# A change to a kernel

A Trainium2 kernel in Tile. Each change is traced through the code before it is run; then its result is given, and at the end why.

## The reference

~~~python
import numpy as np
import jax
import jax.numpy as jnp
def _softmax(x, axis=-1):
    return jax.nn.softmax(x, axis=axis)
def _gelu(x):
    return jax.nn.gelu(x, approximate=True)
def _silu(x):
    return jax.nn.silu(x)
def _sigmoid(x):
    return jax.nn.sigmoid(x)
def _layernorm(x, axis=-1, eps=1e-5):
    m = jnp.mean(x, axis=axis, keepdims=True)
    v = jnp.var(x, axis=axis, keepdims=True)
    return (x - m) / jnp.sqrt(v + eps)
def _scatter_add(tgt, idx, src, axis=0):
    return tgt.at[idx].add(src)
def _segment_sum(src, seg, n):
    return jax.ops.segment_sum(src, seg, n)
kernel_name = 'mk_adj_preln_d2_adj_512_cae5a0'
def setup_inputs(seed: int = 0):
    np.random.seed(seed)
    _w = jnp.asarray
    def _rec_inputs():
        import jax
        import jax.numpy as jnp
        _gk = jax.random.key(seed)
        x = -0.0002928 + 1 * jax.random.normal(jax.random.fold_in(_gk, 1), (4096, 512), jnp.float32)
        _w = (1.0 + jnp.arange(4096, dtype=jnp.float32)) ** -0.5
        _w = _w / _w.mean()
        _pij = jnp.clip(0.000976562 * _w[:, None] * _w[None, :], 0.0, 1.0)
        _a = jax.random.uniform(jax.random.fold_in(_gk, 2), (4096, 4096)) < _pij
        _af = _a.astype(jnp.float32)
        adj = _af
        return x, adj
    x, adj = _rec_inputs()
    def _L0_gnn_setup():
        import jax, jax.numpy as jnp
        import numpy as np
        N = 8192
        D_IN = 512
        D_OUT = 512
        NEG_BIG = -9000000000000000.0
        key = jax.random.key(seed)
        kx, ka, kw, kb, kn, ke = jax.random.split(key, 6)
        x = jax.random.normal(kx, (N, D_IN), dtype=jnp.float32)
        adj = (jax.random.uniform(ka, (N, N)) > 0.9).astype(jnp.float32)
        stdv = 1.0 / np.sqrt(D_OUT)
        weight = jax.random.uniform(kw, (D_IN, D_OUT), minval=-stdv, maxval=stdv, dtype=jnp.float32)
        bias = jax.random.uniform(kb, (D_OUT,), minval=-stdv, maxval=stdv, dtype=jnp.float32)
        node_w = jax.random.uniform(kn, (D_IN, 1), minval=-1.0, maxval=1.0, dtype=jnp.float32)
        stdv_e = 1.0 / np.sqrt(D_IN)
        edge_w = jax.random.uniform(ke, (D_IN, D_IN), minval=-stdv_e, maxval=stdv_e, dtype=jnp.float32)
        return {'x': x, 'adj': adj, 'weight': weight, 'bias': bias, 'node_w': node_w, 'edge_w': edge_w}
    _L0_gnn_all = _L0_gnn_setup()
    _L0_gnn_in = {k: v for k, v in _L0_gnn_all.items() if k in ('weight', 'bias', 'node_w', 'edge_w', )}
    del _L0_gnn_all
    def _L1_gnn_setup():
        import jax, jax.numpy as jnp
        import numpy as np
        N, IN_DIM, H, D = (4096, 512, 8, 64)
        NEG = -1000000000.0
        key = jax.random.key(seed)
        k1, k2, k3, k4, k5, k6 = jax.random.split(key, 6)
        data = jax.random.normal(k1, (N, IN_DIM), dtype=jnp.float32)
        r = jax.random.uniform(k2, (N, N), dtype=jnp.float32)
        connectivity = jnp.where(r < 0.05, 0.0, NEG).astype(jnp.float32)
        lim_w = float(np.sqrt(6.0 / (IN_DIM + H * D)))
        W = jax.random.uniform(k3, (H * D, IN_DIM), jnp.float32, -lim_w, lim_w)
        b = jnp.zeros((H * D,), jnp.float32)
        lim_p = float(np.sqrt(6.0 / (H * D + 1)))
        src_proj = jax.random.uniform(k4, (1, H, D), jnp.float32, -lim_p, lim_p)
        trg_proj = jax.random.uniform(k5, (1, H, D), jnp.float32, -lim_p, lim_p)
        return {'data': data, 'connectivity': connectivity, 'W': W, 'b': b, 'src_proj': src_proj, 'trg_proj': trg_proj}
    _L1_gnn_all = _L1_gnn_setup()
    _L1_gnn_in = {k: v for k, v in _L1_gnn_all.items() if k in ('W', 'b', 'src_proj', 'trg_proj', )}
    del _L1_gnn_all
    return {
        "x": x,
        "adj": adj,
        "L0_gnn_weight": _L0_gnn_in["weight"],
        "L0_gnn_bias": _L0_gnn_in["bias"],
        "L0_gnn_node_w": _L0_gnn_in["node_w"],
        "L0_gnn_edge_w": _L0_gnn_in["edge_w"],
        "L1_gnn_W": _L1_gnn_in["W"],
        "L1_gnn_b": _L1_gnn_in["b"],
        "L1_gnn_src_proj": _L1_gnn_in["src_proj"],
        "L1_gnn_trg_proj": _L1_gnn_in["trg_proj"],
    }
def reference(x, adj, L0_gnn_weight, L0_gnn_bias, L0_gnn_node_w, L0_gnn_edge_w, L1_gnn_W, L1_gnn_b, L1_gnn_src_proj, L1_gnn_trg_proj):
    import jax
    import jax.numpy as jnp
    def _L0_gnn_ref(x, adj, weight, bias, node_w, edge_w):
        import jax, jax.numpy as jnp
        import numpy as np
        N = 8192
        D_IN = 512
        D_OUT = 512
        NEG_BIG = -9000000000000000.0
        node_att = jax.nn.softmax(x @ node_w, axis=0)
        h = x @ edge_w
        e = h @ h.T
        e = jnp.where(adj > 0, e, NEG_BIG)
        edge_att = jax.nn.softmax(e, axis=1)
        combined_att = node_att * edge_att
        support = x @ weight
        output = adj * combined_att @ support
        return output + bias
    def _L1_gnn_ref(data, connectivity, W, b, src_proj, trg_proj):
        import jax, jax.numpy as jnp
        import numpy as np
        N, IN_DIM, H, D = (4096, 512, 8, 64)
        NEG = -1000000000.0
        data1 = (data @ W.T + b).reshape(N, H, D)
        src = jnp.einsum('nhd,xhd->nh', data1, src_proj)
        trg = jnp.einsum('nhd,xhd->nh', data1, trg_proj)
        e = src.T[:, :, None] + trg.T[:, None, :]
        e = jnp.where(e >= 0, e, 0.01 * e)
        e = e + connectivity[None, :, :]
        scores = jax.nn.softmax(e, axis=-1)
        out = jnp.einsum('hnm,hmd->hnd', scores, data1.transpose(1, 0, 2))
        out = out.transpose(1, 0, 2).reshape(N, H * D)
        return out
    h = jnp.maximum(_layernorm(x, axis=-1), 0.0)
    x = x + _L0_gnn_ref(h, adj, L0_gnn_weight, L0_gnn_bias, L0_gnn_node_w, L0_gnn_edge_w)
    h = jnp.maximum(_layernorm(x, axis=-1), 0.0)
    x = x + _L1_gnn_ref(h, adj, L1_gnn_W, L1_gnn_b, L1_gnn_src_proj, L1_gnn_trg_proj)
    return x
~~~

## The kernel

This version passes the check below.

~~~python
from contextlib import ExitStack
import concourse.bass as bass
import concourse.tile as tile
from concourse import bass_isa, mybir
from concourse._compat import with_exitstack
from concourse.masks import make_identity
FP = mybir.dt.float32
AF = mybir.ActivationFunctionType
ALU = mybir.AluOpType
AX = mybir.AxisListType
PSUM = bass.MemoryType.PSUM
DRAM = bass.MemoryType.DRAM
P = 128
NEG_BIG = -9000000000000000.0
LOWEST = -3.0e38
EPS = 1e-5
SLOPE = 0.01
def row_bcast(ap, n, offset=0):
    return bass.AP(tensor=ap.tensor, offset=ap.offset + offset, ap=[[0, P], [1, n]])
@with_exitstack
def kernel_body(
    ctx: ExitStack,
    tc: tile.TileContext,
    x: bass.AP,
    adj: bass.AP,
    adj_t: bass.AP,
    weight: bass.AP,
    bias: bass.AP,
    node_w: bass.AP,
    edge_w: bass.AP,
    w1t: bass.AP,
    b1: bass.AP,
    src_proj: bass.AP,
    trg_proj: bass.AP,
    out: bass.AP,
):
    nc = tc.nc
    N, F = x.shape
    H, D = 8, 64
    HG, WL = 4, 1024
    WT = WL // P
    NT = N // P
    KC = F // P
    BL = 512
    NB = N // BL
    TB = BL // P
    const = ctx.enter_context(tc.tile_pool(name="const", bufs=1))
    dram = ctx.enter_context(tc.tile_pool(name="dram", bufs=1, space=DRAM))
    ident = const.tile([P, P], FP, name="ident")
    make_identity(nc, ident)
    eps = const.tile([P, 1], FP, name="eps")
    nc.vector.memset(eps, EPS)
    x1 = dram.tile([N, F], FP, name="x1")
    z_d = dram.tile([H * NT, P], FP, name="z_d")
    e_d = dram.tile([N, N], FP, name="e_d")
    mx_d = [dram.tile([TB, P], FP, name=f"mx_d{b}") for b in range(NB)]
    xb_d = dram.tile([N, F], FP, name="xb_d")
    big = ctx.enter_context(tc.tile_pool(name="l0", bufs=1))
    sup = big.tile([P, NT, F], FP, name="sup")
    na = big.tile([P, NT], FP, name="na")
    s_n = big.tile([P, H, NT], FP, name="s_n")
    t_m = big.tile([P, H, NT], FP, name="t_m")
    ones = big.tile([P, 1], FP, name="ones")
    nc.vector.memset(ones, 1.0)
    l0 = ExitStack()
    mid = l0.enter_context(tc.tile_pool(name="mid", bufs=1))
    rm = mid.tile([P, NT, NB], FP, name="rm")
    acc_z = mid.tile([P, BL], FP, name="acc_z")
    mb_0 = mid.tile([P, BL], FP, name="mb_0")
    first = ExitStack()
    hep = first.enter_context(tc.tile_pool(name="het", bufs=1))
    he_t = [hep.tile([P, KC, BL], FP, name=f"he_t{b}") for b in range(NB)]
    with tc.tile_pool(name="w0", bufs=1) as wp, tc.tile_pool(name="a0", bufs=2) as ap_, tc.tile_pool(
        name="a0s", bufs=8
    ) as sp, tc.tile_pool(name="a0p", bufs=2, space=PSUM) as pp, tc.manual_schedule():
        we = wp.tile([P, KC, F], FP, name="we")
        ws = wp.tile([P, KC, F], FP, name="ws")
        nw_b = wp.tile([P, F], FP, name="nw_b")
        nw = wp.tile([P, KC], FP, name="nw")
        bias_b = wp.tile([P, F], FP, name="bias_b")
        nc.sync.dma_start(nw, node_w)
        nc.scalar.dma_start(ws, weight.rearrange("(k p) f -> p k f", p=P))
        nc.scalar.dma_start(we, edge_w.rearrange("(k p) f -> p k f", p=P))
        nc.scalar.dma_start(bias_b, row_bcast(bias, F))
        pw = pp.tile([P, KC, P], FP, name="pt")
        for k in range(KC):
            nc.tensor.matmul(pw[:, k, :], nw[:, k:k + 1].to_broadcast([P, P]), ident, start=True, stop=True)
        nc.vector.tensor_copy(nw_b.rearrange("p (k q) -> p k q", k=KC), pw)
        lg = wp.tile([P, NT], FP, name="lg")
        xts, mvs, sds, hs, hts = {}, {}, {}, {}, {}
        def fetch(t):
            xts[t] = sp.tile([P, F], FP, name="xt")
            nc.sync.dma_start(xts[t], x[t * P:(t + 1) * P, :])
        def stats(t):
            st = sp.tile([P, 6], FP, name="st")
            nc.vector.bn_stats(st, xts[t])
            mvs[t] = sp.tile([P, 2], FP, name="mv")
            nc.vector.bn_aggr(mvs[t], st)
            sds[t] = sp.tile([P, 1], FP, name="sd")
            nc.scalar.activation(sds[t], mvs[t][:, 1:2], AF.Sqrt, bias=eps)
        def norm(t):
            rs = sp.tile([P, 1], FP, name="rs")
            nc.vector.reciprocal(rs, sds.pop(t))
            mr = sp.tile([P, 1], FP, name="mr")
            nc.vector.scalar_tensor_tensor(mr, mvs.pop(t)[:, 0:1], -1.0, rs, op0=ALU.mult, op1=ALU.mult)
            hs[t] = sp.tile([P, F], FP, name="h", bufs=5)
            nc.scalar.activation(hs[t], xts[t], AF.Relu, bias=mr, scale=rs)
        def turn(t):
            b, j = divmod(t, TB)
            if j == 0:
                hts[b] = ap_.tile([P, KC, BL], FP, name="h_t")
            h = hs.pop(t)
            pt = pp.tile([P, KC, P], FP, name="pt")
            for k in range(KC):
                nc.tensor.transpose(pt[:, k, :], h[:, k * P:(k + 1) * P], ident)
            hw = sp.tile([P, F], FP, name="hw", bufs=2)
            nc.vector.tensor_tensor_reduce(hw, h, nw_b, 1.0, 0.0, ALU.mult, ALU.add, lg[:, t:t + 1])
            nc.vector.tensor_copy(hts[b][:, :, j * P:(j + 1) * P], pt)
            xb = sp.tile([P, F], FP, name="xb", bufs=1)
            nc.gpsimd.tensor_tensor(xb, xts.pop(t), bias_b, ALU.add)
            nc.gpsimd.dma_start(xb_d[t * P:(t + 1) * P, :], xb)
        def support(t):
            b, j = divmod(t, TB)
            ps = pp.tile([P, F], FP, name="ps")
            for k in range(KC):
                nc.tensor.matmul(ps, hts[b][:, k, j * P:(j + 1) * P], ws[:, k, :],
                                 start=(k == 0), stop=(k == KC - 1))
            nc.vector.tensor_copy(sup[:, t, :], ps)
        def edges(b, d):
            pe = pp.tile([P, BL], FP, name="pe")
            for k in range(KC):
                nc.tensor.matmul(pe, we[:, k, d * P:(d + 1) * P], hts[b][:, k, :],
                                 start=(k == 0), stop=(k == KC - 1))
            nc.scalar.copy(he_t[b][:, d, :], pe)
        done = {fetch: 0, stats: 0, norm: 0}
        def upto(f, t):
            while done[f] < min(t + 1, NT):
                f(done[f])
                done[f] += 1
        def step(t):
            if t < NT:
                ahead = 0 if t < TB else 3
                for u in range(t, t + ahead + 1):
                    upto(fetch, u + 4)
                    upto(stats, u)
                    upto(norm, u)
                    upto(stats, u + 1)
                turn(t)
        for t in range(TB):
            step(t)
            if t > 0:
                support(t - 1)
        support(TB - 1)
        for b in range(NB):
            for j in range(TB):
                edges(b, j)
                step((b + 1) * TB + j)
            if b + 1 < NB:
                for j in range(TB):
                    support((b + 1) * TB + j)
        m1 = sp.tile([P, 1], FP, name="m1")
        nc.vector.tensor_reduce(m1, lg, AX.X, ALU.max)
        m2 = sp.tile([P, 1], FP, name="m2")
        nc.gpsimd.partition_all_reduce(m2, m1, P, bass_isa.ReduceOp.max)
        m3 = sp.tile([P, 1], FP, name="m3")
        nc.vector.tensor_scalar(m3, m2, -1.0, None, ALU.mult)
        s1 = sp.tile([P, 1], FP, name="s1")
        nc.scalar.activation(na, lg, AF.Exp, bias=m3, accum_out=s1)
        s2 = sp.tile([P, 1], FP, name="s2")
        nc.gpsimd.partition_all_reduce(s2, s1, P, bass_isa.ReduceOp.add)
        s3 = sp.tile([P, 1], FP, name="s3")
        nc.vector.reciprocal(s3, s2)
        nc.vector.tensor_scalar(na, na, s3, None, ALU.mult)
    def maxima(i, acc, psum, pool):
        mx = pool.tile([P, TB], FP, name="mx")
        nc.vector.tensor_reduce(mx, rm[:, i * TB:(i + 1) * TB, i:NB], AX.X, ALU.max)
        pc = psum.tile([P, TB, P], FP, name="pt")
        for j in range(TB):
            nc.tensor.transpose(pc[:, j, :], acc[:, j * P:(j + 1) * P], ident)
        cm = pool.tile([P, TB], FP, name="cm")
        nc.vector.tensor_reduce(cm, pc, AX.X, ALU.max)
        nc.vector.tensor_tensor(mx, mx, cm, ALU.max)
        yield
        pm = psum.tile([P, BL], FP, name="pt")
        nc.tensor.transpose(pm[:TB, 0:P], mx, ident)
        ms = pool.tile([TB, P], FP, name="ms")
        nc.vector.tensor_copy(ms, pm[:TB, 0:P])
        nc.gpsimd.dma_start(mx_d[i], ms)
    with tc.tile_pool(name="mx", bufs=1) as mxp, tc.tile_pool(name="b_a", bufs=6) as adjp, tc.tile_pool(
        name="b_e", bufs=4
    ) as esp, tc.tile_pool(name="b_m", bufs=2) as mkp, tc.tile_pool(name="b_s", bufs=2) as sp, tc.tile_pool(
        name="b_p", bufs=6, space=PSUM
    ) as p_e, tc.tile_pool(name="b_x", bufs=2, space=PSUM) as p_x, tc.manual_schedule():
        accs = [mxp.tile([P, BL], FP, name=f"acc{b}") for b in range(NB - 1)] + [acc_z]
        items = [(i, j, t) for i in range(NB) for j in range(i, NB) for t in range(i * TB, (i + 1) * TB)]
        loaded, masks = {}, {}
        def parts(i, j, t):
            w = (j + 1) * BL - t * P if j == i else BL
            return w, (j + 1) * BL - w, P if j == i else 0
        def load(i, j, t):
            w, lo, sk = parts(i, j, t)
            rows = slice(t * P, (t + 1) * P)
            ar = adjp.tile([P, BL], FP, name="ar")
            nc.sync.dma_start(ar[:, :w], adj[rows, lo:lo + w])
            ac = None
            if w > sk:
                ac = adjp.tile([P, BL], FP, name="ac")
                nc.sync.dma_start(ac[:, sk:w], adj_t[rows, lo + sk:lo + w])
            loaded[i, j, t] = ar, ac
        def mask(i, j, t):
            w, lo, sk = parts(i, j, t)
            ar, ac = loaded.pop((i, j, t))
            mk = mkp.tile([P, BL], FP, name="mk")
            nc.vector.tensor_scalar(mk[:, :w], ar[:, :w], 0.0, NEG_BIG, ALU.is_le, ALU.mult)
            mc = None
            if ac is not None:
                mc = mkp.tile([P, BL], FP, name="mc")
                nc.vector.tensor_scalar(mc[:, sk:w], ac[:, sk:w], 0.0, NEG_BIG, ALU.is_le, ALU.mult)
            masks[i, j, t] = mk, mc
        def scores(i, j, t):
            w, lo, sk = parts(i, j, t)
            mk, mc = masks.pop((i, j, t))
            pe = p_e.tile([P, BL], FP, name="pe")
            for k in range(KC):
                nc.tensor.matmul(pe[:, :w], he_t[i][:, k, (t % TB) * P:(t % TB + 1) * P], he_t[j][:, k, BL - w:],
                                 start=(k == 0), stop=(k == KC - 1))
            es = esp.tile([P, BL], FP, name="es")
            nc.scalar.copy(es[:, :w], pe[:, :w])
            nc.gpsimd.dma_start(e_d[t * P:(t + 1) * P, lo:lo + w], es[:, :w])
            nc.vector.tensor_tensor_reduce(mk[:, :w], pe[:, :w], mk[:, :w], 1.0, NEG_BIG, ALU.add, ALU.max,
                                           rm[:, t, j:j + 1])
            if mc is not None:
                acc = accs[j][:, BL - w + sk:]
                if t == 0:
                    nc.vector.tensor_tensor(acc, pe[:, sk:w], mc[:, sk:w], ALU.add)
                else:
                    nc.vector.tensor_tensor(mc[:, sk:w], pe[:, sk:w], mc[:, sk:w], ALU.add)
                    nc.vector.tensor_tensor(acc, acc, mc[:, sk:w], ALU.max)
        nc.vector.memset(accs[0][:, 0:P], LOWEST)
        ends = {}
        for n in range(-6, len(items)):
            for f, ahead in ((load, 6), (mask, 1), (scores, 0)):
                if 0 <= n + ahead < len(items):
                    f(*items[n + ahead])
            if n >= 0:
                i, j, t = items[n]
                if j == NB - 1 and t % TB == TB - 1 and i < NB - 1:
                    ends[n + 2] = ends[n + 3] = maxima(i, accs[i], p_x, sp)
                next(ends.get(n, iter(())), None)
                if (i, j) == (1, 1) and t % TB == TB - 1:
                    nc.sync.dma_start(mb_0, row_bcast(mx_d[0], BL))
    first.close()
    with tc.tile_pool(name="c_a", bufs=11) as adjp, tc.tile_pool(name="c_b", bufs=4) as ebp, tc.tile_pool(
        name="c_e", bufs=9
    ) as etp, tc.tile_pool(name="c_w", bufs=3) as wkp, tc.tile_pool(name="c_t", bufs=3) as atp, tc.tile_pool(
        name="c_m", bufs=2
    ) as mxp, tc.tile_pool(name="c_o", bufs=4) as iop, tc.tile_pool(name="c_s", bufs=2) as sp, tc.tile_pool(
        name="c_p", bufs=1, space=PSUM
    ) as p_o, tc.tile_pool(name="c_q", bufs=3, space=PSUM) as p_t, tc.tile_pool(
        name="c_r", bufs=1, space=PSUM
    ) as p_r, tc.manual_schedule():
        steps = [(b, m) for b in range(NB) for m in range(NT)]
        blk = {}
        src, aj, ex, at = {}, {}, {}, {}
        def rows_of(m):
            return slice(m * P, (m + 1) * P)
        def load(b, m):
            cols = slice(b * BL, (b + 1) * BL)
            if m == 0:
                mb = mxp.tile([P, BL], FP, name="mb") if b else mb_0
                if b:
                    nc.gpsimd.dma_start(mb, row_bcast(mx_d[b], BL))
                blk[b] = [mb, None, None, None]
            if m // TB == b:
                if m % TB == 0:
                    eb = ebp.tile([P, TB, BL], FP, name="eb")
                    for i in range(TB):
                        q = (m + i) * P
                        nc.sync.dma_start(eb[:, i, i * P:], e_d[q:q + P, q:(b + 1) * BL])
                        src[b, m + i] = eb
            elif m // TB < b:
                et = etp.tile([P, BL], FP, name="et")
                nc.sync.dma_start(et, e_d[rows_of(m), cols])
                src[b, m] = et
            elif m % TB == 0:
                eb = ebp.tile([P, TB, BL], FP, name="eb")
                nc.sync.dma_start(eb, e_d[cols, m * P:m * P + BL].rearrange("(j p) f -> p j f", p=P))
                for i in range(TB):
                    src[b, m + i] = eb
            a = adjp.tile([P, BL], FP, name="a")
            nc.sync.dma_start(a, adj_t[rows_of(m), cols])
            aj[b, m] = a
        def turn(b, m):
            i = m % TB
            n = TB if m // TB > b else i if m // TB == b else 0
            eb = src[b, m]
            parts = []
            if n > 0:
                pt = p_t.tile([P, BL], FP, name="pt")
                for j in range(n):
                    nc.tensor.transpose(pt[:, j * P:(j + 1) * P], eb[:, j, i * P:(i + 1) * P], ident)
                parts.append((slice(0, n * P), pt))
            if n < TB:
                parts.append((slice(n * P, BL), eb[:, i, :] if m // TB == b else eb))
            src[b, m] = parts
        def exps(b, m):
            mk = wkp.tile([P, BL], FP, name="mk")
            nc.vector.tensor_scalar(mk, aj[b, m], 0.0, NEG_BIG, ALU.is_le, ALU.mult)
            d = wkp.tile([P, BL], FP, name="d")
            for cs, part in src.pop((b, m)):
                nc.vector.tensor_tensor(d[:, cs], part[:, cs], blk[b][0][:, cs], ALU.subtract)
            nc.vector.tensor_tensor(d, d, mk, ALU.add)
            e = wkp.tile([P, BL], FP, name="ex")
            nc.scalar.activation(e, d, AF.Exp)
            ex[b, m] = e
        def weigh(b, m):
            e = ex[b, m]
            w = atp.tile([P, BL], FP, name="at")
            nc.vector.tensor_tensor(w, e, aj.pop((b, m)), ALU.mult)
            at[b, m] = w
            if m == 0:
                return
            if m == 1:
                racc = mxp.tile([P, BL], FP, name="racc")
                blk[b][1] = racc
                nc.gpsimd.tensor_tensor(racc, ex.pop((b, 0)), e, ALU.add)
            else:
                racc = blk[b][1]
                nc.gpsimd.tensor_tensor(racc, racc, e, ALU.add)
            del ex[b, m]
        def gather(b, m):
            if m == 0:
                blk[b][2] = [p_o.tile([P, F], FP, name=f"po{j}") for j in range(TB)]
                blk[b][3] = []
            if m == TB * 2:
                for j in range(TB):
                    xt = iop.tile([P, F], FP, name="xt")
                    nc.sync.dma_start(xt, xb_d[rows_of(b * TB + j), :])
                    blk[b][3].append(xt)
            mb, racc, po, xts = blk[b]
            last = m == NT - 1
            if last:
                rs = p_r.tile([P, TB], FP, name="rs")
                for j in range(TB):
                    nc.tensor.matmul(rs[:, j:j + 1], racc[:, j * P:(j + 1) * P], ones, start=True, stop=True)
            w = at.pop((b, m))
            for j in range(TB):
                nc.tensor.matmul(po[j], w[:, j * P:(j + 1) * P], sup[:, m, :], start=(m == 0), stop=last)
            if last:
                for j in range(TB):
                    oc = iop.tile([P, F], FP, name="oc")
                    if b < NB - 1:
                        nc.scalar.copy(oc, po[j])
                    left.append((b * TB + j, oc if b < NB - 1 else po[j], oc, rs if j == 0 else None, xts[j]))
        left, scale = [], {}
        def finish():
            t, acc, oc, rs, xt = left.pop(0)
            b, j = divmod(t, TB)
            if j == 0:
                sc = sp.tile([P, TB], FP, name="sc")
                nc.vector.reciprocal(sc, rs)
                nc.vector.tensor_tensor(sc, sc, na[:, b * TB:(b + 1) * TB], ALU.mult)
                scale[b] = sc
            nc.vector.scalar_tensor_tensor(oc, acc, scale[b][:, j:j + 1], xt, op0=ALU.mult, op1=ALU.add)
            nc.gpsimd.dma_start(x1[rows_of(t), :], oc)
        wt = {}
        xl, mvs, sds, hs, hts, vps = {}, {}, {}, {}, {}, {}
        def heads(ap):
            return ap.rearrange("p (h d) -> p h d", h=H)
        def w_fetch():
            wt["w1"] = ebp.tile([P, TB, BL], FP, name="eb")
            nc.scalar.dma_start(wt["w1"], w1t.rearrange("(k p) f -> p k f", p=P))
            for key, ap in (("b", b1), ("s", src_proj), ("t", trg_proj)):
                wt[key] = adjp.tile([P, BL], FP, name="a")
                nc.scalar.dma_start(wt[key], row_bcast(ap, F))
        def fetch(t):
            xl[t] = etp.tile([P, BL], FP, name="et")
            nc.sync.dma_start(xl[t], x1[rows_of(t), :])
        def stats(t):
            st = sp.tile([P, 6], FP, name="st", bufs=4)
            nc.vector.bn_stats(st, xl[t])
            mvs[t] = sp.tile([P, 2], FP, name="mv", bufs=6)
            nc.vector.bn_aggr(mvs[t], st)
            sds[t] = sp.tile([P, 1], FP, name="sd", bufs=6)
            nc.scalar.activation(sds[t], mvs[t][:, 1:2], AF.Sqrt, bias=eps)
        def norm(t):
            rs = sp.tile([P, 1], FP, name="ri", bufs=4)
            nc.vector.reciprocal(rs, sds.pop(t))
            mr = sp.tile([P, 1], FP, name="mr", bufs=4)
            nc.vector.scalar_tensor_tensor(mr, mvs.pop(t)[:, 0:1], -1.0, rs, op0=ALU.mult, op1=ALU.mult)
            hs[t] = atp.tile([P, BL], FP, name="at")
            nc.scalar.activation(hs[t], xl.pop(t), AF.Relu, bias=mr, scale=rs)
        def turn_h(t):
            h = hs.pop(t)
            pt = p_t.tile([P, BL], FP, name="pt")
            for k in range(KC):
                nc.tensor.transpose(pt[:, k * P:(k + 1) * P], h[:, k * P:(k + 1) * P], ident)
            hts[t] = wkp.tile([P, BL], FP, name="d")
            nc.scalar.copy(hts[t], pt)
        def linear(t):
            h_t = hts.pop(t)
            vps[t] = p_o.tile([P, F], FP, name=f"po{t % TB}")
            for k in range(KC):
                nc.tensor.matmul(vps[t], h_t[:, k * P:(k + 1) * P], wt["w1"][:, k, :],
                                 start=(k == 0), stop=(k == KC - 1))
        prs = {}
        def values(t):
            v = sup[:, t, :]
            nc.vector.tensor_tensor(v, vps.pop(t), wt["b"], ALU.add)
            for key, name in (("t", "ex"), ("s", "mk")):
                prs[t, key] = wkp.tile([P, BL], FP, name=name)
                eng = nc.vector if t == NT - 1 and key == "t" else nc.gpsimd
                eng.tensor_tensor(prs[t, key], v, wt[key], ALU.mult)
        def logits(t, keys="ts"):
            for key in keys:
                dst = {"t": t_m, "s": s_n}[key]
                nc.vector.tensor_reduce(dst[:, :, t], heads(prs.pop((t, key))), AX.X, ALU.add)
        tm1 = sp.tile([P, H], FP, name="tm1", bufs=1)
        tmx = sp.tile([H, 1], FP, name="tmx", bufs=1)
        tmb = big.tile([P, H], FP, name="tmb")
        s_d = dram.tile([HG, WT, P], FP, name="s_d")
        end = len(steps)
        def tail(s):
            if s == -6:
                w_fetch()
            if -6 <= s and s + 6 < NT:
                fetch(s + 6)
            if s == -2:
                stats(0)
                stats(1)
                norm(0)
                stats(2)
                norm(1)
            if s >= 0:
                if 0 < s:
                    values(s - 1)
                if s + 2 < NT:
                    norm(s + 2)
                if s + 3 < NT:
                    stats(s + 3)
                if s == 0:
                    turn_h(0)
                if s + 1 < NT:
                    turn_h(s + 1)
                linear(s)
                if s > 1:
                    logits(s - 2)
                if s == WT + 2:
                    pt = p_t.tile([P, BL], FP, name="pt")
                    for h in range(HG):
                        nc.tensor.transpose(pt[:WT, h * P:(h + 1) * P], s_n[:, h, 0:WT], ident)
                    st = sp.tile([WT, HG, P], FP, name="s_t", bufs=1)
                    nc.vector.tensor_copy(st.rearrange("t h p -> t (h p)"), pt[:WT, :])
                    nc.gpsimd.dma_start(s_d.rearrange("h t p -> t h p"), st)
        stages = ((load, 8), (turn, 3), (exps, 2), (weigh, 1), (gather, 0))
        for s in range(-8, end):
            for f, ahead in stages:
                if 0 <= s + ahead < end:
                    f(*steps[s + ahead])
                if f is weigh:
                    if left and s % NT > 1:
                        finish()
                    tail(s - end)
                    if s == 3:
                        ending = maxima(NB - 1, acc_z, p_t, sp)
                    if s in (3, 4):
                        next(ending, None)
        while left:
            finish()
        for s in range(NT):
            tail(s)
        logits(NT - 2, "t")
        nc.vector.tensor_reduce(tm1, t_m[:, :, 0:NT - 1], AX.X, ALU.max)
        values(NT - 1)
        logits(NT - 1, "t")
        nc.vector.tensor_tensor(tm1, tm1, t_m[:, :, NT - 1], ALU.max)
        pt = p_t.tile([P, BL], FP, name="pt")
        nc.tensor.transpose(pt[:H, 0:P], tm1, ident)
        logits(NT - 2, "s")
        nc.vector.tensor_reduce(tmx, pt[:H, 0:P], AX.X, ALU.max)
        logits(NT - 1, "s")
        pb = p_t.tile([P, BL], FP, name="pt")
        nc.tensor.matmul(pb[:, 0:H], tmx.to_broadcast([H, P]), ident[:H, :H], start=True, stop=True)
        nc.vector.tensor_copy(tmb, pb[:, 0:H])
    l0.close()
    l1 = ctx.enter_context(tc.tile_pool(name="l1", bufs=1))
    va = sup.rearrange("p t (h d) -> p t h d", h=H)
    g_m = l1.tile([P, H, NT], FP, name="g_m")
    d_m = l1.tile([P, H, NT], FP, name="d_m")
    ngd_m = l1.tile([P, H // HG, NT], FP, name="ngd_m")
    ld_m = l1.tile([P, H // HG, NT], FP, name="ld_m")
    d0_m = l1.tile([P, H // 2, NT, 2], FP, name="d0_m")
    d0_0 = l1.tile([P, H // 2, P // 4], FP, name="d0_0")
    zo = l1.tile([P, 3], FP, name="zo")
    HV = WL // BL
    JT = BL // P
    Q = P // 4
    BY_DMA = [m for m in range(2, NT - 5) if m % 4 != 1]
    with tc.tile_pool(name="p", bufs=2) as prp, tc.tile_pool(name="e", bufs=3) as ep, tc.tile_pool(
        name="z", bufs=8
    ) as zp, tc.tile_pool(name="e3", bufs=2) as e3p, tc.tile_pool(name="rl", bufs=2) as rlp, tc.tile_pool(
        name="ac", bufs=2
    ) as acp, tc.tile_pool(name="io1", bufs=3) as iop, tc.tile_pool(name="os", bufs=1) as osp, tc.tile_pool(
        name="s1", bufs=1
    ) as sp, tc.tile_pool(name="p_x", bufs=1, space=PSUM) as p_x, tc.tile_pool(
        name="p_v", bufs=1, space=PSUM
    ) as p_v, tc.tile_pool(name="p_t1", bufs=1, space=PSUM) as p_t, tc.manual_schedule():
        groups = [(b, g) for b in range(N // WL) for g in range(H // HG)]
        steps = [(i, m) for i in range(len(groups)) for m in range(NT)]
        zs_, ra, ex, e3, rl, pr, acc, pv, late = {}, {}, {}, {}, {}, {}, {}, {}, {}
        ORDER = (3, 0, 1, 2)
        for t, val in ((d0_0, 0.0), (d0_m, 0.0), (zo[:, 0:2], 0.0), (zo[:, 2:3], 1.0)):
            nc.gpsimd.memset(t, val)
        def tables():
            for h in range(H):
                nc.scalar.activation(s_n[:, h, :], s_n[:, h, :], AF.Relu, bias=tmb[:, h:h + 1])
                if h % 3 == 2:
                    yield
            nc.scalar.activation(s_n, s_n, AF.Exp, scale=-(1.0 - SLOPE))
            yield
            s_f = s_n.rearrange("p h t -> p (h t)")
            for c in range(H * NT // P):
                pz = p_t.tile([P, P], FP, name="pt")
                nc.tensor.transpose(pz, s_f[:, c * P:(c + 1) * P], ident)
                yield
                zt = sp.tile([P, P], FP, name="zt")
                nc.scalar.copy(zt, pz)
                nc.gpsimd.dma_start(z_d[c * P:(c + 1) * P, :], zt)
            yield
        pick = sp.tile([P, 2, 4], FP, name="pick")
        row = ident.rearrange("p (r s) -> p s r", s=Q)
        nc.vector.tensor_copy(pick, row[:, 0:2, :])
        nc.vector.tensor_tensor(pick[:, 1, 0:HV], pick[:, 1, 0:HV], row[:, 2, HV:2 * HV], ALU.add)
        def zload(i, k):
            b, g = groups[i]
            zs_[i, k] = zp.tile([P, WL], FP, name="z")
            nc.sync.dma_start(zs_[i, k], row_bcast(z_d, WL, (g * HG + k) * N + b * WL))
        def load(i, m):
            b, g = groups[i]
            e = ep.tile([P, WL], FP, name="e")
            nc.sync.dma_start(e, adj_t[m * P:(m + 1) * P, b * WL:(b + 1) * WL])
            ra[i, m] = e
            if i + 1 < len(groups) and m in (20, 22, 24, 26):
                zload(i + 1, ORDER[(m - 20) // 2])
        def scale(i, m):
            if i < H // HG:
                for h in range(groups[i][1] * HG + 1, groups[i][1] * HG + 3):
                    nc.scalar.activation(va[:, m, h, :], va[:, m, h, :], AF.Copy, scale=d_m[:, h, m:m + 1])
        def exps(i, m):
            x_ = p_x.tile([P, WL], FP, name="ex")
            nc.scalar.activation(x_, ra.pop((i, m)), AF.Exp)
            ex[i, m] = x_
        def factors(i, m):
            last_exps(i, m)
            relus(i, m)
        def last_exps(i, m):
            h = groups[i][1] * HG
            x_ = e3p.tile([P, WL], FP, name="e3")
            nc.scalar.activation(x_, ra[i, m], AF.Exp, bias=ld_m[:, h // HG, m:m + 1])
            e3[i, m] = x_
        def relus(i, m):
            h = groups[i][1] * HG
            r = rlp.tile([P, WL], FP, name="rl")
            nc.scalar.activation(r, zs_[i, 0], AF.Relu, bias=ngd_m[:, h // HG, m:m + 1], scale=d_m[:, h, m:m + 1])
            rl[i, m] = r
        def weigh(i, m, order=ORDER):
            h = groups[i][1] * HG
            x_ = ex.pop((i, m))
            for k in order:
                w = prp.tile([P, WL], FP, name=f"pr{k}", bufs=2 if k in (1, 2) else 3)
                if k == 0:
                    nc.vector.scalar_tensor_tensor(w, rl.pop((i, m)), ngd_m[:, h // HG, m:m + 1], x_,
                                                   op0=ALU.subtract, op1=ALU.mult)
                else:
                    nc.vector.scalar_tensor_tensor(w, zs_[i, k], g_m[:, h + k, m:m + 1],
                                                   e3.pop((i, m)) if k == 3 else x_,
                                                   op0=ALU.max, op1=ALU.mult)
                pr[i, m, k] = w
            w = pr[i, m, 3]
            if m == 1:
                acc[i, 3] = acp.tile([P, WL], FP, name="acc3")
                nc.gpsimd.tensor_tensor(acc[i, 3], pr[i, 0, 3], w, ALU.add)
            elif 1 < m < NT - 1:
                nc.gpsimd.tensor_tensor(acc[i, 3], acc[i, 3], w, ALU.add)
            if m in BY_DMA:
                n = BY_DMA.index(m)
                if n < 2:
                    acc[i, 0, n] = acp.tile([P, WL], FP, name=f"acc0{n}", bufs=1)
                    nc.gpsimd.dma_start(acc[i, 0, n], pr[i, m, 0])
                else:
                    nc.gpsimd.dma_start(acc[i, 0, n % 2], pr[i, m, 0], accum_op=ALU.add)
        def gather(i, m):
            b, g = groups[i]
            last = m == NT - 1
            if m == 0:
                pv[i] = ([[p_v.tile([P, BL], FP, name=f"pv{c}{q}") for q in range(HV)] for c in range(2)],
                         p_v.tile([P, BL], FP, name="dn"))
            v, dn = pv[i]
            by_pe = [u for u in range(NT) if u not in BY_DMA]
            side = sum(u < m for u in by_pe) % 2
            for c, pair in enumerate(((3, 0), (1, 2))):
                for q in range(HV):
                    for r in (side, 1 - side):
                        k = pair[r]
                        for c0 in range(0, D, Q):
                            nc.tensor.matmul(v[c][q][r * D + c0:r * D + c0 + Q, :],
                                             va[:, m, g * HG + k, c0:c0 + Q],
                                             pr[i, m, k][:, q * BL:(q + 1) * BL], start=(m == 0), stop=last)
            def den(r, w, src, q, **fl):
                nc.tensor.matmul(dn[r * Q:r * Q + w.shape[1], :], w, src[:, q * BL:(q + 1) * BL], **fl)
            for r in (side, 1 - side):
                for q in range(HV):
                    hk = g * 2 + r
                    den(r * HV + q, d0_m[:, hk, m, :] if m else d0_0[:, hk, :], pr[i, m, r + 1], q,
                        start=(m == 0), stop=False)
            if m in by_pe:
                for q in range(HV):
                    den(side * HV + q, zo[:, 1 - side:3], pr[i, m, 0], q, start=False, stop=False)
            if last:
                for q in range(HV):
                    den(HV + q, zo[:, 1:3], pr[i, m, 3], q, start=False, stop=False)
                for q in range(HV):
                    den(q, zo[:, 1:3], acc[i, 0, 1], q, start=False, stop=False)
                for r, a in enumerate((acc[i, 0, 0], acc[i, 3])):
                    for q in range(HV):
                        den(r * HV + q, zo[:, 1:3], a, q, start=False, stop=True)
            for k in range(HG):
                pr.pop((i, m - 1, k), None)
            if last:
                os_ = [[osp.tile([P, BL], FP, name=f"os{c}{q}") for q in range(HV)] for c in range(2)]
                for c in range(2):
                    for q in range(HV):
                        nc.scalar.copy(os_[c][q], v[c][q])
                late[i] = os_, dn
        def denominators(i):
            os_, dn = late.pop(i)
            od = osp.tile([P, BL], FP, name="od")
            nc.scalar.copy(od, dn)
            yield os_
            pd = p_t.tile([P, JT, 2, 4], FP, name="pt")
            for j in range(JT):
                nc.tensor.matmul(pd[:, j, :, :].rearrange("p e r -> p (e r)"), od[:, j * P:(j + 1) * P],
                                 pick.rearrange("p e r -> p (e r)"), start=True, stop=True)
            yield
            rd = sp.tile([P, JT, 2, 4], FP, name="rd")
            nc.vector.reciprocal(rd, pd)
            yield rd
        def share(rd, t, r):
            q, j = divmod(t, JT)
            k = ORDER[r]
            e, r4 = (0, (k - 1) * HV + q) if k in (1, 2) else (1, (HV if k else 0) + q)
            return rd[:, j, e, r4:r4 + 1]
        def turn(os_, t, pt):
            q, j = divmod(t, JT)
            for c in range(2):
                nc.tensor.transpose(pt[:, 2 * c:2 * c + 2, :].rearrange("p k d -> p (k d)"),
                                    os_[c][q][:, j * P:(j + 1) * P], ident)
        def part(ap, i, t, n):
            b, g = groups[i]
            t += b * WT
            return ap[t * P:(t + n) * P, g * HG * D:(g + 1) * HG * D].rearrange("(j p) (h d) -> p j h d", p=P, h=HG)
        def finish(i):
            dens = denominators(i)
            os_ = next(dens)
            yield
            next(dens)
            yield
            rd = next(dens)
            pts, os2 = {}, {}
            for t in range(WT + 4):
                if 0 < t <= WT:
                    if t % 2:
                        o = iop.tile([P, 2, HG, D], FP, name="o")
                    for r, k in enumerate(ORDER):
                        nc.scalar.activation(o[:, (t - 1) % 2, k, :], pts[t - 1][:, r, :], AF.Copy,
                                             scale=share(rd, t - 1, r))
                    if t % 2 == 0:
                        nc.gpsimd.dma_start(o, part(x1, i, t - 2, 2), accum_op=ALU.add)
                        os2[t] = o
                if t - 3 in os2:
                    nc.sync.dma_start(part(out, i, t - 5, 2), os2[t - 3])
                if t < WT:
                    pts[t] = p_t.tile([P, HG, D], FP, name="pt")
                    turn(os_, t, pts[t])
                yield
        def finish_last(i):
            ys = [ep.tile([P, WT // 2, HG, D], FP, name="e") for _ in range(2)]
            for n in range(2):
                nc.sync.dma_start(ys[n], part(x1, i, n * WT // 2, WT // 2))
            yield
            dens = denominators(i)
            os_ = next(dens)
            pts = [p_v.tile([P, HG, D], FP, name=f"pv{c}{q}") for q in range(HV) for c in range(2)]
            xs = p_x.tile([P, 4, HG, D], FP, name="ex")
            pts += [xs[:, n, :, :] for n in range(4)]
            for t in range(4):
                turn(os_, t, pts[t])
            next(dens)
            for t in range(4, WT):
                turn(os_, t, pts[t])
            rd = next(dens)
            o = [prp.tile([P, WT // 2, HG, D], FP, name=f"pr{n + 1}") for n in range(2)]
            for t in range(WT):
                n, j = divmod(t, WT // 2)
                to, y = o[n][:, j, :, :], ys[n][:, j, :, :]
                if t % 3 == 1:
                    for r, k in enumerate(ORDER):
                        nc.scalar.activation(to[:, k, :], pts[t][:, r, :], AF.Copy, scale=share(rd, t, r))
                    nc.gpsimd.tensor_tensor(to, to, y, ALU.add)
                else:
                    for r, k in enumerate(ORDER):
                        nc.vector.scalar_tensor_tensor(to[:, k, :], pts[t][:, r, :], share(rd, t, r), y[:, k, :],
                                                       op0=ALU.mult, op1=ALU.add)
            for t in range(0, WT, 2):
                n, j = divmod(t, WT // 2)
                nc.sync.dma_start(part(out, i, t, 2), o[n][:, j:j + 2, :, :])
            yield
        load(0, 0)
        for k in ORDER:
            zs_[0, k] = zp.tile([P, WL], FP, name="z")
            nc.sync.dma_start(zs_[0, k], row_bcast(s_d, WL, k * WL))
        load(0, 1)
        load(0, 2)
        first_e = ra[0, 0]
        exps(0, 0)
        ra[0, 0] = first_e
        def row_factors(k):
            z = zs_[0, k]
            nc.vector.tensor_scalar(z, z, tmb[:, k:k + 1], 0.0, ALU.add, ALU.max)
            nc.scalar.activation(z, z, AF.Exp, scale=-(1.0 - SLOPE))
        row_factors(3)
        nc.vector.tensor_tensor(t_m, t_m, tmb.unsqueeze(2).to_broadcast([P, H, NT]), ALU.subtract)
        nc.vector.tensor_scalar(ld_m, t_m[:, HG - 1::HG, :], SLOPE, None, ALU.mult)
        nc.scalar.activation(g_m, t_m, AF.Exp, scale=1.0 - SLOPE)
        last_exps(0, 0)
        del ra[0, 0]
        nc.scalar.activation(d_m, t_m, AF.Exp, scale=SLOPE)
        for k in (1, 2, 0):
            row_factors(k)
        nc.vector.scalar_tensor_tensor(ngd_m, g_m[:, 0::HG, :], -1.0, d_m[:, 0::HG, :], op0=ALU.mult, op1=ALU.mult)
        relus(0, 0)
        for t, val in ((d0_0, 0.0), (d0_m, 0.0), (zo[:, 0:2], 0.0), (zo[:, 2:3], 1.0)):
            nc.gpsimd.memset(t, val)
        for g in range(H // HG):
            nc.gpsimd.tensor_copy(d0_m[:, 2 * g:2 * g + 2, :, 0], d_m[:, HG * g + 1:HG * g + 3, :])
        nc.gpsimd.tensor_copy(d0_0[:, :, 0], d0_m[:, :, 0, 0])
        weigh(0, 0, (3, 1, 2, 0))
        scale(0, 0)
        factors(0, 1)
        scale(0, 1)
        stages = ((load, 3), (exps, 1), (weigh, 1), (factors, 2), (scale, 2), (gather, 0))
        for s in range(len(steps)):
            for f, ahead in stages:
                if s + ahead < len(steps):
                    f(*steps[s + ahead])
            if s == 0:
                ending = tables()
            elif s % NT == 0:
                ending = finish(s // NT - 1)
            if s == len(steps) - 2:
                ending = finish_last(len(groups) - 1)
            next(ending, None)
        for _ in ending:
            pass
def kernel(**inputs):
    import numpy as np
    import concourse.bacc as bacc
    from concourse.bass_utils import run_bass_kernel_spmd
    def c(a):
        return np.ascontiguousarray(a)
    g = {k: np.asarray(v) for k, v in inputs.items()}
    arrays = {
        "x": c(g["x"]),
        "adj": c(g["adj"]),
        "adj_t": c(g["adj"].T),
        "weight": c(g["L0_gnn_weight"]),
        "bias": c(g["L0_gnn_bias"]),
        "node_w": c(g["L0_gnn_node_w"].reshape(-1, P).T),
        "edge_w": c(g["L0_gnn_edge_w"]),
        "w1t": c(g["L1_gnn_W"].T),
        "b1": c(g["L1_gnn_b"]),
        "src_proj": c(g["L1_gnn_src_proj"].reshape(-1)),
        "trg_proj": c(g["L1_gnn_trg_proj"].reshape(-1)),
    }
    arrays = {f"in_{k}_dram": v for k, v in arrays.items()}
    nc = bacc.Bacc("TRN2", target_bir_lowering=False, num_devices=1)
    args = [nc.dram_tensor(k, v.shape, mybir.dt.from_np(v.dtype), kind="ExternalInput").ap()
            for k, v in arrays.items()]
    args.append(nc.dram_tensor("out_0_dram", g["x"].shape, FP, kind="ExternalOutput").ap())
    with tile.TileContext(nc) as tc:
        kernel_body(tc, *args)
    r = run_bass_kernel_spmd(nc, [arrays], core_ids=[0])
    return r.results[0]["out_0_dram"]
~~~

## The check

Each version is built for the chip and then run in the instruction-level simulator with its race detector on. The run must end, and the outputs must be finite and agree with the reference within bounds. A version can fail by a data race, a semaphore race, a deadlock, NaN or inf, wrong values, a read of memory that it has not written, or a refusal by the build. The simulator fills memory that was never written with NaN and refuses most reads of bytes that still belong to an earlier tile. Tile gives a tile its slot at its first write; tiles of one tag take their slots in the order in which the code first writes them, while other ready work may be reordered; a deadlock over slots is found when the kernel is built.

## Change 1, to the kernel above

~~~diff
--- before.py
+++ after.py
@@ -68,8 +68,10 @@
     acc_z = mid.tile([P, BL], FP, name="acc_z")
     mb_0 = mid.tile([P, BL], FP, name="mb_0")
     first = ExitStack()
-    hep = first.enter_context(tc.tile_pool(name="het", bufs=1))
-    he_t = [hep.tile([P, KC, BL], FP, name=f"he_t{b}") for b in range(NB)]
+    he_t = []
+    for b in range(NB):
+        hep = first.enter_context(tc.tile_pool(name=f"het{b}", bufs=1))
+        he_t.append(hep.tile([P, KC, BL], FP, name=f"he_t{b}"))
     with tc.tile_pool(name="w0", bufs=1) as wp, tc.tile_pool(name="a0", bufs=2) as ap_, tc.tile_pool(
         name="a0s", bufs=8
     ) as sp, tc.tile_pool(name="a0p", bufs=2, space=PSUM) as pp, tc.manual_schedule():
@@ -81,7 +83,7 @@
         nc.sync.dma_start(nw, node_w)
         nc.scalar.dma_start(ws, weight.rearrange("(k p) f -> p k f", p=P))
         nc.scalar.dma_start(we, edge_w.rearrange("(k p) f -> p k f", p=P))
-        nc.scalar.dma_start(bias_b, row_bcast(bias, F))
+        nc.gpsimd.dma_start(bias_b, row_bcast(bias, F))
         pw = pp.tile([P, KC, P], FP, name="pt")
         for k in range(KC):
             nc.tensor.matmul(pw[:, k, :], nw[:, k:k + 1].to_broadcast([P, P]), ident, start=True, stop=True)
@@ -89,7 +91,7 @@
         lg = wp.tile([P, NT], FP, name="lg")
         xts, mvs, sds, hs, hts = {}, {}, {}, {}, {}
         def fetch(t):
-            xts[t] = sp.tile([P, F], FP, name="xt")
+            xts[t] = sp.tile([P, F], FP, name="xt", bufs=9)
             nc.sync.dma_start(xts[t], x[t * P:(t + 1) * P, :])
         def stats(t):
             st = sp.tile([P, 6], FP, name="st")
@@ -113,9 +115,9 @@
             pt = pp.tile([P, KC, P], FP, name="pt")
             for k in range(KC):
                 nc.tensor.transpose(pt[:, k, :], h[:, k * P:(k + 1) * P], ident)
-            hw = sp.tile([P, F], FP, name="hw", bufs=2)
+            nc.vector.tensor_copy(hts[b][:, :, j * P:(j + 1) * P], pt)
+            hw = sp.tile([P, F], FP, name="hw", bufs=1)
             nc.vector.tensor_tensor_reduce(hw, h, nw_b, 1.0, 0.0, ALU.mult, ALU.add, lg[:, t:t + 1])
-            nc.vector.tensor_copy(hts[b][:, :, j * P:(j + 1) * P], pt)
             xb = sp.tile([P, F], FP, name="xb", bufs=1)
             nc.gpsimd.tensor_tensor(xb, xts.pop(t), bias_b, ALU.add)
             nc.gpsimd.dma_start(xb_d[t * P:(t + 1) * P, :], xb)
@@ -139,18 +141,29 @@
                 done[f] += 1
         def step(t):
             if t < NT:
-                ahead = 0 if t < TB else 3
-                for u in range(t, t + ahead + 1):
-                    upto(fetch, u + 4)
-                    upto(stats, u)
-                    upto(norm, u)
-                    upto(stats, u + 1)
+                upto(fetch, t + 7)
+                upto(stats, t + 4)
+                upto(norm, t + 3)
                 turn(t)
-        for t in range(TB):
-            step(t)
-            if t > 0:
-                support(t - 1)
-        support(TB - 1)
+        upto(fetch, 7)
+        upto(stats, 1)
+        upto(norm, 0)
+        upto(stats, 2)
+        upto(norm, 1)
+        turn(0)
+        upto(stats, 3)
+        upto(norm, 2)
+        turn(1)
+        support(0)
+        upto(norm, 3)
+        turn(2)
+        support(1)
+        upto(stats, 5)
+        upto(norm, 4)
+        turn(3)
+        support(2)
+        upto(norm, 5)
+        support(3)
         for b in range(NB):
             for j in range(TB):
                 edges(b, j)
@@ -245,9 +258,9 @@
             if n >= 0:
                 i, j, t = items[n]
                 if j == NB - 1 and t % TB == TB - 1 and i < NB - 1:
-                    ends[n + 2] = ends[n + 3] = maxima(i, accs[i], p_x, sp)
+                    ends[n + 2] = ends[min(n + 5, len(items) - 1)] = maxima(i, accs[i], p_x, sp)
                 next(ends.get(n, iter(())), None)
-                if (i, j) == (1, 1) and t % TB == TB - 1:
+                if (i, j) == (1, 3) and t % TB == TB - 1:
                     nc.sync.dma_start(mb_0, row_bcast(mx_d[0], BL))
     first.close()
     with tc.tile_pool(name="c_a", bufs=11) as adjp, tc.tile_pool(name="c_b", bufs=4) as ebp, tc.tile_pool(
@@ -496,15 +509,17 @@
     JT = BL // P
     Q = P // 4
     BY_DMA = [m for m in range(2, NT - 5) if m % 4 != 1]
-    with tc.tile_pool(name="p", bufs=2) as prp, tc.tile_pool(name="e", bufs=3) as ep, tc.tile_pool(
-        name="z", bufs=8
-    ) as zp, tc.tile_pool(name="e3", bufs=2) as e3p, tc.tile_pool(name="rl", bufs=2) as rlp, tc.tile_pool(
-        name="ac", bufs=2
-    ) as acp, tc.tile_pool(name="io1", bufs=3) as iop, tc.tile_pool(name="os", bufs=1) as osp, tc.tile_pool(
-        name="s1", bufs=1
-    ) as sp, tc.tile_pool(name="p_x", bufs=1, space=PSUM) as p_x, tc.tile_pool(
-        name="p_v", bufs=1, space=PSUM
-    ) as p_v, tc.tile_pool(name="p_t1", bufs=1, space=PSUM) as p_t, tc.manual_schedule():
+    with tc.tile_pool(name="p", bufs=2) as prp, tc.tile_pool(name="rl", bufs=2) as rlp, tc.tile_pool(
+        name="io1", bufs=3
+    ) as iop, tc.tile_pool(name="za", bufs=1) as zp0, tc.tile_pool(name="e3", bufs=2) as e3p, tc.tile_pool(
+        name="zb", bufs=1
+    ) as zp1, tc.tile_pool(name="e", bufs=3) as ep, tc.tile_pool(name="ac", bufs=2) as acp, tc.tile_pool(
+        name="os", bufs=1
+    ) as osp, tc.tile_pool(name="s1", bufs=1) as sp, tc.tile_pool(
+        name="p_x", bufs=1, space=PSUM
+    ) as p_x, tc.tile_pool(name="p_v", bufs=1, space=PSUM) as p_v, tc.tile_pool(
+        name="p_t1", bufs=1, space=PSUM
+    ) as p_t, tc.manual_schedule():
         groups = [(b, g) for b in range(N // WL) for g in range(H // HG)]
         steps = [(i, m) for i in range(len(groups)) for m in range(NT)]
         zs_, ra, ex, e3, rl, pr, acc, pv, late = {}, {}, {}, {}, {}, {}, {}, {}, {}
@@ -533,7 +548,7 @@
         nc.vector.tensor_tensor(pick[:, 1, 0:HV], pick[:, 1, 0:HV], row[:, 2, HV:2 * HV], ALU.add)
         def zload(i, k):
             b, g = groups[i]
-            zs_[i, k] = zp.tile([P, WL], FP, name="z")
+            zs_[i, k] = (zp1 if i % 2 else zp0).tile([P, WL], FP, name=f"z{k}")
             nc.sync.dma_start(zs_[i, k], row_bcast(z_d, WL, (g * HG + k) * N + b * WL))
         def load(i, m):
             b, g = groups[i]
@@ -703,21 +718,26 @@
             for t in range(WT):
                 n, j = divmod(t, WT // 2)
                 to, y = o[n][:, j, :, :], ys[n][:, j, :, :]
-                if t % 3 == 1:
+                if t % 2:
                     for r, k in enumerate(ORDER):
                         nc.scalar.activation(to[:, k, :], pts[t][:, r, :], AF.Copy, scale=share(rd, t, r))
-                    nc.gpsimd.tensor_tensor(to, to, y, ALU.add)
                 else:
                     for r, k in enumerate(ORDER):
                         nc.vector.scalar_tensor_tensor(to[:, k, :], pts[t][:, r, :], share(rd, t, r), y[:, k, :],
                                                        op0=ALU.mult, op1=ALU.add)
+                if t % 2 == 0 and t:
+                    n, j = divmod(t - 1, WT // 2)
+                    to, y = o[n][:, j, :, :], ys[n][:, j, :, :]
+                    nc.vector.tensor_tensor(to, to, y, ALU.add)
+            nc.vector.tensor_tensor(o[1][:, WT // 2 - 1, :, :], o[1][:, WT // 2 - 1, :, :],
+                                    ys[1][:, WT // 2 - 1, :, :], ALU.add)
             for t in range(0, WT, 2):
                 n, j = divmod(t, WT // 2)
                 nc.sync.dma_start(part(out, i, t, 2), o[n][:, j:j + 2, :, :])
             yield
         load(0, 0)
         for k in ORDER:
-            zs_[0, k] = zp.tile([P, WL], FP, name="z")
+            zs_[0, k] = zp0.tile([P, WL], FP, name=f"z{k}")
             nc.sync.dma_start(zs_[0, k], row_bcast(s_d, WL, k * WL))
         load(0, 1)
         load(0, 2)
~~~

### Trace

1. Hunks in order.
 - `he_t`: eight pools `het0`..`het7`, one [P,4,512] tile each, all entered in `first`.
 - `bias_b` load moves from the scalar queue to gpsimd.
 - `xt` gets bufs=9; `hw` drops to bufs=1 and its reduce moves behind the copy into `hts[b]`.
 - `step` and the prologue are rewritten.
 - The second half of `maxima` moves to `min(n + 5, len(items) - 1)`; the `mb_0` load moves to (1,3).
 - The L1 pools are reordered; pool `z` (8 slots, one tag) becomes `za`/`zb` with tags z0..z3.
 - `finish_last`: odd t on ScalarE, the adds move from gpsimd to vector.

2. `he_t`. Each tile is 4*512*4 = 8 KiB, eight in all as before, so the sum does not grow. Pools opened after them (`w0`, `a0`, `b_*`) close before `first.close()`, which unwinds `het7` down to `het0`. `edges` writes `he_t[b][:, d, :]`, and `scores` reads `he_t[i]` and `he_t[j]` by the same list index. Nothing is lost by the split.

3. `bias_b`. Is it on chip before the first reader? The reader is `nc.gpsimd.tensor_tensor(xb, xts.pop(t), bias_b, ALU.add)`. The DMA is issued on the same queue earlier in program order, and issue is not completion, but the tile is written by a tracked DMA, so Tile places the completion wait. No cast or transpose is asked, and the source is a plain row broadcast; the Trainium skill allows a plain DMA from gpsimd.

4. Space in phase A. `xt` adds one 2048-byte slot and `hw` gives one back: net 0.

5. `xt` slots. The prologue fetches 0..7 into slots 0..7. The next fetch is step(4), `upto(fetch, 11)`: tile 8 takes slot 8, and 9, 10, 11 take slots 0, 1, 2. Those need tiles 0..2 released; their last reader is the gpsimd add in `turn(0..2)`, already written above. Step 5 fetches 12 into slot 3, after `turn(3)`. In a middle step t, fetch t+7 takes the slot of t-2, turned two steps earlier. From t = 25 the `min(t + 1, NT)` bound stops new fetches. No slot waits on later code.

6. Prologue order: does every `norm(t)` follow `stats(t)`, and every `turn(t)` follow `norm(t)`? stats 0,1; norm 0; stats 2; norm 1; turn 0; stats 3; norm 2; turn 1; support 0; norm 3; turn 2; support 1; stats 4,5; norm 4; turn 3; support 2; norm 5; support 3. Each pop finds its key. Step 4 does stats 6,7,8 and norm 6,7, then turn 4; tile 8 was fetched in that same step. In steady state the order is stats t+4, norm t+3, turn t.

7. Slots of `h` (bufs=5). Live at most: step 4 holds 4,5,6,7 = 4 tiles. In the prologue it is 2 (0 and 1 before turn 0). `mv` and `sd` with 8 slots hold three pending at most. `hts`: `hts[1]` begins at turn 4, `hts[2]` at turn 8 in the b=1 loop, where `edges(0, 3)` has already passed. `pt`, `ps`, `pe` stay two banks each.

8. Swap of reduce and copy. The reduce reads `h` and `nw_b`, the copy reads `pt`; neither reads the other's output. `hw` with one slot is only a write-after-write on VectorE, tracked by Tile. `lg[:, t:t + 1]` is still written for each t.

9. `maxima` timing. Block 0 covers items 0..31, so n = 31 gives 33 and 36. The (1,·) items start at 32: (1,1) is 32-35, (1,2) 36-39, (1,3) 40-43. The `mb_0` load is traced at n = 43, after the `mx_d[0]` DMA at 36. At the old place, 35, it would have preceded the write; at the new one it follows it.

10. The last blocks. i = 6 ends at n = len-5, with four items of block 7 left: keys len-3 and min(len, len-1) = len-1. i = 5 ends eight earlier: keys len-11 and len-8. No key is overwritten, and n = len-1 is reached, so `mx_d[6]` is written. Between the two halves `mx` must survive: `b_s` has two slots per tag and no other generator runs in between. Does `accs[i]` still change? It is read in the first half, which has not moved, and its last update is in (i,i). `pc` and `pm` use the two `p_x` banks.

11. L1 pools. The sum: z was 8*4096 bytes, now two pools of 4*4096. Fourteen context managers stand in one `with`, under Python's nesting limit of 20. The new order lays the pools over different bytes of the closed phase C pools; those accesses come earlier in the program, and a first write waits for their release, so no cycle arises.

12. z slots. Group 0 in `zp0`, group 1 in `zp1`, group 2 in `zp0` again, loaded at (1,20), (1,22), (1,24), (1,26). The last readers of `zs_[0, k]` are `relus` and `weigh` at (0,31), written long before. Group 3 takes `zp1` at group 2's m = 20, after group 1's end. Group 7's loads are the last; `i + 1 < len(groups)` stops there. Each tag has one live tile per pool. The in-place `row_factors(k)` writes the same `zs_[0, k]`. No use of the old name `zp` is left.

13. `finish_last` coverage. t = 0,2,4,6 on VectorE with the fused add. t = 1,3,5,7 by activation, with adds: at t=2 for 1, at t=4 for 3 (n=0, j=3), at t=6 for 5 (n=1, j=1), and after the loop `o[1][:, 3]`, which is t=7. Each odd tile gets y exactly once, and the output DMAs come after all adds. Operands are SBUF [P,4,64], all from partition 0, so the two-input hang form of the Trainium skill's VectorE page does not apply.

14. PSUM banks there. `xs` is 4 KiB, two banks: t=4,5 in one, t=6,7 in the other. Now VectorE reads t=4 and ScalarE t=5 of one bank. Can they collide? The Trainium skill's PSUM page makes even two reads of one bank and quadrant an error, but both are reads of one tile `xs`, and Tile serializes two engines in the same bank of one tensor. The order 4, then 5, is program order, so it cannot cycle; t=6 on VectorE is in the other bank. pts 0..3 have one bank each.

15. RAW from ScalarE to VectorE on `o[n][:, j]`: tracked by Tile. `o` takes pr1 and pr2 slots, whose last `gather` is written before; `late[i]` is set in the final gather before `denominators` pops it.

16. Weighing. No fault was found. The riskiest new access is the `mb_0` load against the delayed `mx_d[0]` write, closed by `(i, j) == (1, 3)` at item 43 against 36. Next is the shared bank of t=4 and 5, closed by Tile's bank tracking. What remains is builder behaviour with the reordered pools. The forecast is a pass.

Verdict before the run: it passes the check (chance of passing: 90 in 100).

### Result

The version passed the check.

## Why change 1 passed

A near version produced NaN or inf:

~~~text
NonfiniteError: mx_d0_70 has 65536 nan elements, 100%
~~~

From that version to this one:

~~~diff
--- before.py
+++ after.py
@@ -259,7 +259,7 @@
                 i, j, t = items[n]
                 if j == NB - 1 and t % TB == TB - 1 and i < NB - 1:
-                    ends[n + 2] = ends[n + 5] = maxima(i, accs[i], p_x, sp)
+                    ends[n + 2] = ends[min(n + 5, len(items) - 1)] = maxima(i, accs[i], p_x, sp)
                 next(ends.get(n, iter(())), None)
-                if (i, j) == (1, 1) and t % TB == TB - 1:
+                if (i, j) == (1, 3) and t % TB == TB - 1:
                     nc.sync.dma_start(mb_0, row_bcast(mx_d[0], BL))
     first.close()
~~~

The place easiest to break is the DRAM hand-over through `mx_d[0]` in block b. `maxima` writes it only after its `yield`, and the change delays that half. Block i=0 has items 0 to 31, so the halves now run at items 33 and 36 instead of 33 and 34. The read `nc.sync.dma_start(mb_0, row_bcast(mx_d[0], BL))` stood at the last item of (1, 1), which is 35. With `(i, j) == (1, 3)` it stands at item 43, after the write.

The near version kept (1, 1) with `ends[n + 5]`, so the load was traced at 35, before the write at 36. Tile orders a read behind writes already traced, so the DMA read memory never written. The message fits: it names mx_d0, and 65536 is 128 × 512, the size of that broadcast read. The rule comes from the code order and the checker's NaN fill.

The `min` closes a second hole. Block i=6 ends at `len(items) - 5`, so plain `n + 5` equals `len(items)`, an item the loop never reaches, and `mx_d[6]` would stay unwritten. The message does not show that one, and it was not run alone.

The remaining edits keep producers before consumers: nine `xt` slots with lookahead 7, and z tiles alternating between `zp0` and `zp1`.

The trace in hindsight. The forecast was right. Step 9 decided it: items 36 and 43, and "at the old place, 35, it would have preceded the write", which is the near version's failure. Step 10 recounts correctly to the key `len(items) - 1`, which keeps `mx_d[6]` written.



Steps 3, 11 and 14 rested partly on the builder: the DMA completion wait, the reordered pools' space and slots, and bank tracking inside `xs`. Step 11's nesting limit is not printed either. The pass settles all three for the build and the simulator. The chip was not run.

To carry over. When a delayed generator half writes a DRAM tile, number the loop items of that write and of its first read, and check that the last block's delayed key still falls inside the loop.
